# A change to a kernel

A Trainium2 kernel in raw Bass. Each change is traced through the code before it is run; then its result is given, and at the end why.

## The inputs

The reference program's inputs, by name, type and shape:

~~~text
x: float32 [8, 128, 256]
fside_S2_0: float32 [128]
ctx_2048: float32 [8, 128, 256]
mask_SxS2_bc0: bool [128, 128]
mask_BxS2_bk0: bool [8, 128]
L0_attn_Wq: float32 [256, 256]
L0_attn_Wk: float32 [256, 256]
L0_attn_Wv: float32 [256, 256]
L0_attn_Wo: float32 [256, 256]
L0_attn_bo: float32 [256]
L0_xattn_k: float32 [16, 256]
L0_ffn_shared_w1: float32 [2, 256, 176]
L0_ffn_shared_b1: float32 [2, 176]
L0_ffn_shared_w2: float32 [2, 176, 256]
L0_ffn_shared_b2: float32 [2, 256]
L0_ffn_routed_w1: float32 [16, 256, 176]
L0_ffn_routed_b1: float32 [16, 176]
L0_ffn_routed_w2: float32 [16, 176, 256]
L0_ffn_routed_b2: float32 [16, 256]
L0_ffn_centroids: float32 [16, 256]
L0_ffn_bias: float32 [16]
L1_attn_Wq: float32 [256, 256]
L1_attn_bq: float32 [256]
L1_attn_Wk: float32 [256, 256]
L1_attn_bk: float32 [256]
L1_attn_Wv: float32 [256, 256]
L1_attn_bv: float32 [256]
L1_attn_Wo: float32 [256, 256]
L1_attn_bo: float32 [256]
L1_xattn_Wq: float32 [256, 256]
L1_xattn_bq: float32 [256]
L1_xattn_Wk: float32 [64, 256]
L1_xattn_bk: float32 [64]
L1_xattn_Wv: float32 [64, 256]
L1_xattn_bv: float32 [64]
L1_xattn_Wo: float32 [256, 256]
L1_xattn_bo: float32 [256]
L1_ffn_router_w: float32 [32, 256]
L1_ffn_e_bias: float32 [32]
L1_ffn_W_gate: float32 [32, 256, 128]
L1_ffn_W_up: float32 [32, 256, 128]
L1_ffn_W_down: float32 [32, 128, 256]
L1_ffn_shared_gate: float32 [256, 256]
L1_ffn_shared_up: float32 [256, 256]
L1_ffn_shared_down: float32 [256, 256]
~~~

## The kernel

This version passes the check below. Parts that the changes do not touch are left out, as marked.

~~~python
from contextlib import ExitStack
import concourse.bass as bass
from concourse import mybir
from concourse.alu_op_type import AluOpType as ALU
ACT = mybir.ActivationFunctionType
AX = mybir.AxisListType
F32 = mybir.dt.float32
BF16 = mybir.dt.bfloat16
F16 = mybir.dt.float16
U8 = mybir.dt.uint8
U16 = mybir.dt.uint16
P = 128
B = 8
D = 256
DC = D // P
T = B * P
# ... lines 17 to 19 left out
HF = 512
NH = T // HF
CH, CI = 16, 8
NS, NR, FF, KR = 2, 16, 176, 4
NE0 = NS + NR
F0 = NE0 * FF
NB0 = -(-F0 // P)
# ... lines 27 to 33 stand in the diff
SC = SLOTS // P
SCALE1 = 2.5
ESPAN = [(0, 11), (11, 22), (22, 32)]
# ... lines 37 to 40 left out
def decoder_kernel(nc, A, out):
    ctx = ExitStack()
    with ctx:
        def sb(name, shape, dt=F32):
            return ctx.enter_context(nc.sbuf_tensor(name, shape, dt))
        sems = {}
        def S(name):
            if name not in sems:
                sems[name] = ctx.enter_context(nc.semaphore(name))
            return sems[name]
        X = sb("X", [P, B, D])
# ... lines 52 to 57 left out
        WTs = [sb(f"WT{i}", [P, 4, DC, D]) for i in range(2)]
# ... lines 59 to 63 left out
        before = sb("before", [P, P], BF16)
        onesb = sb("onesb", [P, P], BF16)
        slot_iota = sb("slot_iota", [P, CAP])
# ... lines 67 to 81 left out
        mx = sb("mx", [P, 4, 8], BF16)
# ... lines 83 to 106 left out
        attT = R2[:, 15488:15488 + 2 * D].rearrange("p (n c t) -> p n c t", n=2, c=DC)
# ... lines 108 to 143 left out
        Pm = R2[:, 0:B * SLOTS // 2].bitcast(F16).rearrange("p (b s) -> p b s", b=B)
# ... lines 145 to 148 left out
        w3 = R2[:, 15408:15408 + B * 48].bitcast(F16).rearrange("p (b e) -> p b e", b=B)
# ... lines 150 to 156 left out
        vl1 = wr0[:, 1344:1600].rearrange("p (b e) -> p b e", b=B)
# ... lines 158 to 182 left out
        t2 = pb1[:, 320:448].rearrange("p (g a) -> p g a", a=2)
        sel1 = pb1[:, 448:704].rearrange("p (b e) -> p b e", b=B)
        selb1 = pb1[:, 704:832].bitcast(BF16).rearrange("p (b e) -> p b e", b=B)
# ... lines 186 to 195 left out
        PS = ctx.enter_context(nc.psum_tensor("PS", [P, 8, 512], F32))
        def bank(i, n=512, parts=P):
            return PS[0:parts, i, 0:n]
        g_scr = nc.dram_tensor("g_scr", (NE0, T), F32, kind="Internal").ap()
        qk_scr = [nc.dram_tensor(f"qk_scr{i}", (4, D, T), F16, kind="Internal").ap() for i in range(3)]
        SELF0 = dict(n="a0", pair=pair0, LM=LMs, H=16, dv=16, upb=2, wt=0, sc=0.25, qb=0, vb=None, ob=0, KS=KSa)
        SELF1 = dict(n="a1", pair=pair1, LM=LMs, H=16, dv=16, upb=2, wt=1, sc=0.25, qb=1, vb=1, ob=2, KS=KSb)
        CROSS = dict(n="ax", LM=LMs, H=32, dv=8, upb=4, wt=0, sc=float(8.0 ** -0.5), qb=2, vb=3, ob=4, KS=KSx)
        ATTENTIONS = [SELF0, SELF1, CROSS]
        def past(c, event):
            total = 0
            for a in ATTENTIONS[:ATTENTIONS.index(c)]:
                units = a["upb"] * B
                total += {"qk_ps": 2 * 4, "qk_hi": 2 * 4, "qk": 2 * 4, "stacked": 16 * 12, "parked": 16 * 2,
                          "s": units, "st": units, "pv": units, "nT": units, "t1": units, "att": units,
                          "lm": 2 * units, "mx": 2 * units, "exp": 2 * units}.get(event, B)
            return total
        FIRST = [(SELF0, 0)]
        SECOND = [(SELF1, 0), (CROSS, CROSS_FROM)]
        def units_of(c):
            return c["upb"] * B
        def steps(run, more):
            c, start = run[-1]
            return range(start + units_of(c) + more)
        def unit_at(run, t, lag):
            for c, start in run:
                u = t - start - lag
                if 0 <= u < units_of(c):
                    return c, u
            return None, None
        def batch_at(run, t, lag):
            c, u = unit_at(run, t, lag)
# ... lines 228 to 239 stand in the diff
                return [(4 * (4 * gh + j) + 2 * rp + k, 32 * (2 * rp + k), 24, 4 * gh + j)
                        for k in range(2) for j in range(4)]
            return [(8 * (u % 2) + 2 * j + k, 64 * k, 48, 4 * (u % 2) + j) for k in range(2) for j in range(4)]
        def mask_of(c, b):
            return xmask[:, b, :] if c is CROSS else causal[:, :]
        def first_products(c, half):
            return (1, 0) if c["n"] == "a1" and half == 0 else (0, 1)
# ... lines 247 to 271 left out
        UNITS = ([(blk, half) for blk in range(NB0 - TAIL) for half in range(NH)]
                 + [(blk, half) for half in range(NH) for blk in range(NB0 - TAIL, NB0)])
        N0 = len(UNITS)
        HALF_DONE = [max(i for i in range(N0) if UNITS[i][1] == half) for half in range(NH)]
# ... lines 276 to 292 left out
        def _(sp):
            def load(dst, src, sem, **kw):
                sp.dma_start(dst, src, **kw).then_inc(S(sem), 16)
# ... lines 296 to 298 left out
            def stack_rows(scr, to, parts, c, ts, sem):
# ... lines 300 to 302 left out
                for tile in range(tiles):
                    for term, part in enumerate(parts):
                        row = pitch * tile + dv * term
                        if to is KSx:
# ... lines 307 to 309 left out
                        sp.dma_start(to[row:row + dv, :, ts], src).then_inc(S(sem), 16)
            def stack(c):
                scr = qk_scr[ATTENTIONS.index(c)]
                for half in range(NH):
                    ts = slice(half * HF, (half + 1) * HF)
                    for n, w in enumerate(first_products(c, half)):
                        sp.wait_ge(S("att_qk_hi"), past(c, "qk_hi") + 4 * half + 2 * (n + 1))
                        sp.wait_ge(S("att_qk"), past(c, "qk") + 4 * half + 2 * (n + 1))
# ... lines 318 to 324 stand in the diff
            load(Toe[:, :, :], A["toe"], "toe_loaded")
            load(CT[:, :, :], A["ctx"], "ctx_loaded")
            load(WTs[1][:, :, :, :], A["wt_a1"], "w_a1")
            sp.wait_ge(S("att_st"), 2 * B)
            load(W1[:, :, :], A["w1"], "w_e0")
            load(W2[:, :, :], A["w2"], "w_e0")
            load(b2cat[:, :], A["b2"], "b_e0")
            load(m8[:, :], A["masks"], "b_ax")
            for half in range(NH):
                ts = slice(half * HF, (half + 1) * HF)
                sp.wait_ge(S("g0T"), half + 1)
                sp.dma_start(g_scr[:, ts], g0T[:, ts]).then_inc(S("g_parked"), 16)
            sp.wait_ge(S("g_parked"), 16 * NH)
            def gates(n):
                i = GATED[n]
                ts = slice(UNITS[i][1] * HF, (UNITS[i][1] + 1) * HF)
                if n >= 4:
                    sp.wait_ge(S("hg"), n - 3)
                for e, lo, hi in gate_rows(i):
                    sp.dma_start(grow[lo:hi, n % 4, :],
                                 g_scr[e:e + 1, ts].broadcast_to([hi - lo, HF])).then_inc(S(f"grow{n % 4}"), 16)
            for n in range(4):
                gates(n)
            sp.wait_ge(S("kx_lo"), NH)
            for part in range(2):
                sp.dma_start(qk_scr[2][2 + part, 0:64, :], kx[:, part, :]).then_inc(S("kx_parked"), 16)
            sp.wait_ge(S("att_proj"), B)
            load(WTs[0][:, :, :, :], A["wt_ax"], "w_ax")
            for n in range(4, len(GATED)):
                gates(n)
            stack(SELF1)
            sp.wait_ge(S("w16_hi"), 2 * NB0)
            sp.wait_ge(S("w16_lo"), 2 * NB0)
            sp.wait_ge(S("kx_parked"), 32)
            for half in range(NH):
                stack_rows(qk_scr[2], KSx, (2, 3, 2), CROSS, slice(half * HF, (half + 1) * HF), f"kx_stacked{half}")
# ... lines 361 to 369 stand in the diff
                sp.wait_ge(S("qx_lo"), 2 * (q + 1))
                for part in range(2):
                    sp.dma_start(qk_scr[2][part, :, ts].rearrange("(c p) t -> p c t", p=P),
                                 qx[:, part, :, ts]).then_inc(S("qx_parked"), 16)
# ... lines 374 to 379 stand in the diff
            experts(10, 12)
            experts(12, 16)
            sp.wait_ge(S("gather_ps"), 1)
            experts(16, 20)
            for gr in range(NGR):
                if gr + 5 < NGR:
                    sp.wait_ge(S("y_ps"), gr + 1)
                    experts(GE * (gr + 5), GE * (gr + 6))
                sp.wait_ge(S("yp"), gr + 1)
                for p in PIECES:
                    if p[0] // GE == gr and p[0] % 4 != 3:
                        sp.dma_start(*dense(p)).then_inc(S(f"yd{gr}"), 16)
            for b in range(B):
                sp.wait_ge(S("x_updated"), 5 * B + b + 1)
                sp.dma_start(out[:, b, :], X[:, b, :]).then_inc(S("stored"), 16)
            sp.wait_ge(S("stored"), 16 * B)
        @block.gpsimd
        def _(pool):
            chain = [0]
            def link(ins):
                chain[0] += 1
                ins.then_inc(S("pool_chain"), 1)
                pool.wait_ge(S("pool_chain"), chain[0])
# ... lines 403 to 416 left out
            g.affine_select(out=ident[:, :], in_=ident[:, :], compare_op=ALU.not_equal, fill=1.0, base=0,
                            pattern=[[-1, P]], channel_multiplier=1).then_inc(S("const"), 1)
            def add_row(c, stage, b):
                pool.wait_ge(S("rows"), 16)
                pool.wait_ge(S("ln_done"), stage * B + b + 1)
                g.tensor_tensor(X[:, b, :], X[:, b, :], bbc[:, c["ob"], :], ALU.add).then_inc(S("x_biased"), 1)
            def low_part(stage, b):
                pool.wait_ge(S("xh_hi"), split_before(stage) + b + 1)
                g.tensor_tensor(high_low(stage, b, 1), xn[:, b, :], high_low(stage, b, 0),
                                ALU.subtract).then_inc(S("xh_lo"), 1)
            def weights_low(sem, n, lo, w, hi):
# ... lines 428 to 439 stand in the diff
                            pool.wait_ge(S("xmask"), 2)
                        else:
                            pool.wait_ge(S("const"), 4)
                        n = number(c, u)
                        if n >= 3:
                            pool.wait_ge(S("att_st"), n - 2)
                        for k in range(2):
                            pool.wait_ge(S("att_mx"), 2 * n + k + 1)
                            g.tensor_tensor(LMs[:, n % 3, 4 * k:4 * k + 4, :],
# ... lines 449 to 463 stand in the diff
            g.affine_select(out=identb[:, :], in_=identb[:, :], compare_op=ALU.not_equal, fill=1.0, base=0,
                            pattern=[[-1, P]], channel_multiplier=1).then_inc(S("const"), 1)
            pool.wait_ge(S("const"), 1)
            g.tensor_scalar(negidb[:, :], ident[:, :], -1.0, None, ALU.mult).then_inc(S("const"), 1)
            link(g.memset(causal[:, :], 0.0))
            g.affine_select(out=causal[:, :], in_=causal[:, :], compare_op=ALU.is_ge, fill=NEG, base=0,
                            pattern=[[-1, P]], channel_multiplier=1).then_inc(S("const"), 1)
            pool.wait_ge(S("const"), 1)
            g.tensor_copy(identh[:, :], ident[:, :]).then_inc(S("const"), 1)
            band(chgroup, chgroup[:, :].rearrange("p (a i) -> p a i", a=CH), 0, CI - 1,
                 [[-CI, CH], [0, CI]]).then_inc(S("const"), 1)
            link(g.memset(onesb[:, :], 1.0))
            g.affine_select(out=before[:, :], in_=onesb[:, :], compare_op=ALU.is_ge, fill=0.0, base=-1,
                            pattern=[[1, P]], channel_multiplier=-1).then_inc(S("const"), 1)
            g.iota(slot_iota[:, :], pattern=[[1, CAP]], base=-1000, channel_multiplier=0,
                   allow_small_or_imprecise_dtypes=True).then_inc(S("const"), 1)
# ... lines 480 to 484 left out
            for h in range(CH):
                if h >= 2:
                    pool.wait_ge(S("conv_done"), 2 * (h - 1))
                for m in range(DC):
                    v = xnT[:, m, :].rearrange("p (b c) -> p b c", b=B)[:, :, h * CI:(h + 1) * CI]
                    k = ctxT[:, m, :].rearrange("p (b c) -> p b c", b=B)[:, :, h * CI:(h + 1) * CI]
                    g.tensor_tensor(kv[:, h % 2, m, :].rearrange("p (b j i) -> p b j i", b=B, j=CI),
                                    v.unsqueeze(2).broadcast_to([P, B, CI, CI]),
                                    k.unsqueeze(3).broadcast_to([P, B, CI, CI]),
                                    ALU.mult).then_inc(S("kv_ready"), 1)
                if h % 2 == 0:
# ... lines 496 to 498 left out
                    g.tensor_tensor(ub[:, b, :], ub[:, b, :], CT[:, b, :], ALU.mult).then_inc(S("ub"), 1)
# ... lines 500 to 546 left out
        def _(act):
            s = nc.scalar
            chain = [0]
            def link(ins):
                chain[0] += 1
                ins.then_inc(S("act_chain"), 1)
                act.wait_ge(S("act_chain"), chain[0])
            def xnt(stage, b):
                act.wait_ge(S("xnT_ps"), stage * B + b + 1)
                if stage >= 2:
                    s.activation(xnT16[:, :, :, b * P:(b + 1) * P],
                                 turned(stage, b).bitcast(F16).rearrange("p (n c t) -> p n c t", n=2, c=DC),
                                 ACT.Copy).then_inc(S("xnT_ready"), 1)
                    return
                s.activation(xnT[:, :, b * P:(b + 1) * P], turned(stage, b).rearrange("p (c t) -> p c t", c=DC),
                             ACT.Copy).then_inc(S("xnT_ready"), 1)
            def high_part(stage, b):
# ... lines 564 to 567 left out
                s.activation(high_low(stage, b, 0), xn[:, b, :], ACT.Copy).then_inc(S("xh_hi"), 1)
            def weights_high(sem, hi, w):
                s.activation(hi, w, ACT.Copy).then_inc(S(sem + "_hi"), 1)
            def prepare(c, stage):
                act.wait_ge(S("small"), 16)
                i = 0
                for half in range(NH):
                    for b in range(4 * half, 4 * half + 4):
                        xnt(stage, b)
                    for w in first_products(c, half):
                        for cc in range(DC):
                            i += 1
                            act.wait_ge(S("att_qk_ps"), past(c, "qk_ps") + i)
                            s.activation(c["pair"][:, 2 * w, cc, half * HF:(half + 1) * HF], bank(2 * w + cc), ACT.Identity,
                                         bias=bcol[:, c["qb"], 2 * w + cc:2 * w + cc + 1]).then_inc(S("att_qk_hi"), 1)
# ... lines 583 to 585 left out
            def cross_keys():
                for half in range(NH):
# ... lines 588 to 590 left out
            def cross_queries(q, cc):
                act.wait_ge(S("qx_ps"), DC * q + cc + 1)
                s.activation(qx[:, 0, cc, q * 256:(q + 1) * 256], query_place(q, cc), ACT.Identity,
                             bias=bcol[:, 2, cc:cc + 1]).then_inc(S("qx_hi"), 1)
            def attention(run):
                if run is SECOND:
# ... lines 597 to 603 stand in the diff
                        weights_high("w16ax", W16ax[:, 0], WTs[0][:, 0])
                    if run is SECOND and t - CROSS_FROM in (16, 20):
# ... lines 606 to 611 stand in the diff
                        act.wait_ge(S("att_pv"), n + 1)
                        if n >= 2:
# ... lines 614 to 631 stand in the diff
                    if c:
                        n = number(c, u)
                        act.wait_ge(S("att_st"), n + 1)
                        if n >= 4:
                            act.wait_ge(S("att_pv"), n - 3)
                        for k in range(2):
# ... lines 638 to 644 stand in the diff
            act.dma_start(small[:, :], A["small"]).then_inc(S("small"), 16)
            act.dma_start(bbc[:, :, :], A["rows"]).then_inc(S("rows"), 16)
            prepare(SELF0, 0)
            attention(FIRST)
            for b in range(B):
                act.wait_ge(S("ln_done"), B + b + 1)
                s.activation(ub[:, b, :], xn[:, b, :], ACT.Copy, scale=skip[:, 0:1]).then_inc(S("xn_skip"), 1)
            def up_high(blk):
# ... lines 653 to 655 left out
                s.activation(w1s[blk % RINGW][:, 0, :, 0:m], W1[:, :, blk * P:blk * P + m],
                             ACT.Copy).then_inc(S("w16_hi"), 1)
            def down_high(blk):
                m = block_rows(blk)
                s.activation(w2s[blk % RINGW][0:m, 0, :], W2[0:m, blk, :], ACT.Copy).then_inc(S("w16_hi"), 1)
# ... lines 661 to 771 left out
        def _(dve):
            v = nc.vector
            chain = [0]
            def link(ins):
                chain[0] += 1
                ins.then_inc(S("dve_chain"), 1)
                dve.wait_ge(S("dve_chain"), chain[0])
# ... lines 779 to 783 left out
                v.tensor_tensor(x, x, src, ALU.add).then_inc(S("x_updated"), 1)
# ... lines 785 to 803 left out
            def prepare(c, half_done=None):
# ... lines 805 to 810 left out
                for half in range(NH):
# ... lines 812 to 826 left out
                    for b in range(4 * half, 4 * half + 4):
                        dve.wait_ge(S("att_v_ps"), past(c, "v_ps") + b + 1)
# ... lines 829 to 832 left out
                        else:
                            v.tensor_tensor(to, of, bbc[:, c["vb"], :].rearrange("p (h e) -> p h e", h=16),
                                            ALU.add).then_inc(S("att_v"), 1)
            def cross_keys():
                for half in range(NH):
                    ts = slice(half * HF, (half + 1) * HF)
                    dve.wait_ge(S("kx_hi"), half + 1)
                    v.scalar_tensor_tensor(kx[:, 1, ts], bank(6 + half, parts=64), bcol[0:64, 2, 2:3], kx[:, 0, ts],
                                           ALU.add, ALU.subtract).then_inc(S("kx_lo"), 1)
                dve.wait_ge(S("vx_ps"), 1)
                v.tensor_tensor(VX[:, :, :], bank(3).rearrange("p (b e) -> p b e", b=B),
                                bbc[:, 3, 0:64].unsqueeze(1).broadcast_to([P, B, 64]), ALU.add).then_inc(S("vx"), 1)
            def cross_values(part):
# ... lines 846 to 852 left out
                elif part == 2:
                    dve.wait_ge(S("b_ax"), 16)
                    v.tensor_tensor(xmask[:, :, :], mk8[:, :, :],
                                    mq8[:, :].unsqueeze(1).broadcast_to([P, B, P]), ALU.max).then_inc(S("xmask"), 1)
                else:
                    dve.wait_ge(S("xmask"), 1)
                    v.tensor_scalar(xmask[:, :, :], xmask[:, :, :], NEG, None, ALU.mult).then_inc(S("xmask"), 1)
            def cross_queries(q, cc):
                ts = slice(q * 256, (q + 1) * 256)
                dve.wait_ge(S("qx_hi"), DC * q + cc + 1)
# ... lines 863 to 870 stand in the diff
                        nb = past(c, "t2") + u // upb
                        dve.wait_ge(S("att_t1"), n + 1)
                        r = rec[:, n % 2, :].rearrange("p (j k) -> p j k", j=4)
                        if c is CROSS:
# ... lines 875 to 879 left out
                            to = att[:, nb % 2, u % 2 * P:(u % 2 + 1) * P].rearrange("p (j k d) -> p j k d", j=4, k=2)
                        if u % upb == 0 and nb >= 2:
                            dve.wait_ge(S("att_t2"), nb - 1)
# ... lines 883 to 912 stand in the diff
                        cross_values(t // 2)
            prepare(SELF0)
            attention(FIRST)
            dve.wait_ge(S("ctx_loaded"), 16)
            dve.wait_ge(S("ln_done"), 2 * B)
            def skipped(b):
                dve.wait_ge(S("skip_ps"), b + 1)
                v.tensor_tensor(wb[:, b, :], CT[:, b, :], bank(4 + b % 2, 256), ALU.mult).then_inc(S("wb_ready"), 1)
            for h in range(CH):
                for m in range(DC):
# ... lines 923 to 926 left out
                    v.tensor_tensor(z, bank(i % 4).rearrange("p (b j i) -> p b j i", b=B, j=CI),
                                    x1.unsqueeze(2).broadcast_to([P, B, CI, CI]), ALU.mult).then_inc(S("z"), 1)
                    dve.wait_ge(S("z"), i + 1)
                    v.tensor_reduce(oT[:, m, :].rearrange("p (b c) -> p b c", b=B)[:, :, h * CI:(h + 1) * CI],
                                    z, AX.X, ALU.add).then_inc(S("oT"), 1)
# ... lines 932 to 956 left out
            v.tensor_tensor(gf0[:, :, NS:NE0], gv0, gr0.unsqueeze(2).broadcast_to([P, B, NR]),
                            ALU.mult).then_inc(S("gf0"), 1)
            def gated(i):
                if i in GATED:
# ... lines 961 to 965 left out
                    v.tensor_tensor(hg[0:m, i % 3, :], hid[0:m, i % 4, :], grow[0:m, n % 4, :],
                                    ALU.mult).then_inc(S("hg"), 1)
# ... lines 968 to 975 left out
            def half_done(half):
                dve.wait_ge(S("down0"), HALF_DONE[half] + 1)
                for t in range(4):
                    flat_update(half, t)
            def flat_update(half, t):
                b = 4 * half + t
                dve.wait_ge(S("x_flat"), b + 1)
                update(b, 2, summed(half, t))
            for i in range(N0):
                gated(i)
                if i >= 1:
# ... lines 987 to 997 stand in the diff
            attention(SECOND)
            v.memset(gs1[:, :, NG1:13], NEG)
            link(v.memset(mk1[:, :, E1:36], NEG))
            dve.wait_ge(S("score1"), 1)
            link(v.tensor_tensor(sb1, rs1, ebias[:, :].unsqueeze(1).broadcast_to([P, B, E1]), ALU.add))
            pairs = sb1.rearrange("p b e -> p (b e)").rearrange("p (g a c) -> p g a c", a=2, c=2)
            v.tensor_reduce(big1, pairs, AX.X, ALU.max)
            link(v.tensor_reduce(small1, pairs, AX.X, ALU.min))
            v.tensor_tensor(t1, big1[:, :, 0], big1[:, :, 1], ALU.add)
            link(v.tensor_tensor(t2, big1, small1, ALU.add))
            link(v.tensor_tensor(t2[:, :, 0], t2[:, :, 0], t2[:, :, 1], ALU.max))
# ... lines 1009 to 1018 left out
            link(v.tensor_tensor(mk1[:, :, 0:E1].rearrange("p b (g k) -> p b g k", g=NG1),
                                 sb1.rearrange("p b (g k) -> p b g k", g=NG1),
                                 gmask1.unsqueeze(3).broadcast_to([P, B, NG1, E1 // NG1]), ALU.mult))
            for b in range(B):
                ins = v.max(m81[:, b, :], mk1[:, b, 0:E1])
            link(ins)
            link(v.memset(m81[:, :, K1:8], NEG))
            for b in range(B):
                ins = v.match_replace(out=rp1[:, b, :], in_to_replace=m81[:, b, :], in_values=mk1[:, b, :], imm_value=FAR)
# ... lines 1028 to 1049 stand in the diff
                    link(v.tensor_tensor(gt1, gt1, w3[:, :, part * E1:(part + 1) * E1], ALU.subtract))
            v.memset(su1, 0.0).then_inc(S("w3"), 1)
            link(v.memset(Xp[:, :, SLOTS:SLOTS + 24], 0.0))
            dve.wait_ge(S("gather_ps"), 1)
            for k, (e0, e1) in enumerate(ESPAN):
                v.tensor_copy(Xp[:, 1, e0 * CAP:e1 * CAP], bank(2 * k + 1, (e1 - e0) * CAP)).then_inc(S("Xp1"), 1)
            dve.wait_ge(S("slot_of"), 1)
            for hb in range(2):
# ... lines 1058 to 1063 left out
                v.tensor_reduce(wslot[:, 5 * hb:5 * hb + 5], wprod, AX.XY, ALU.add).then_inc(S("wslot"), 1)
# ... lines 1065 to 1070 left out
            for gr in range(NGR):
# ... lines 1072 to 1074 left out
                v.tensor_tensor(eh[:, gr % 2], esig[:, gr % 2],
                                bank(gr % 2).rearrange("p (a w) -> p a w", a=2)[:, :, I1:2 * I1], ALU.mult).then_inc(S("eh"), 1)
# ... lines 1077 to 1079 left out
            for k in range(SC):
                dve.wait_ge(S("y_hi"), k + 1)
                v.scalar_tensor_tensor(Y2[:, 1, k, :], Yd[:, k, :], wslot[:, k:k + 1],
                                       Y2[:, 0, k, :], ALU.mult, ALU.subtract).then_inc(S("y_lo"), 1)
# ... lines 1084 to 1087 left out
        def _(pe):
            PRODUCTS = ((0, 0), (0, 1), (1, 0))
            def mm(o_, l, r, start, stop):
                return nc.tensor.matmul(o_, l, r, start=start, stop=stop)
# ... lines 1092 to 1098 left out
            def xnt(stage, b):
# ... lines 1100 to 1103 left out
                if stage >= 2:
                    pe.wait_ge(S("xh_hi"), split_before(stage) + b + 1)
                    pe.wait_ge(S("xh_lo"), split_before(stage) + b + 1)
                    o_ = turned(stage, b).bitcast(F16).rearrange("p (n c t) -> p n c t", n=2, c=DC)
# ... lines 1108 to 1121 left out
            def prepare(c, stage):
                WT = WTs[c["wt"]]
                def queries_or_keys(half, w):
                        pe.wait_ge(S("xnT_ready"), stage * B + 4 * half + 4)
                        for cc in range(DC):
                            if half:
                                pe.wait_ge(S("att_qk"), past(c, "qk") + 4)
# ... lines 1129 to 1137 left out
                def values(half):
                    for b in range(4 * half, 4 * half + 4):
                        ring = value_ring(c, half)
                        if b >= ring:
                            pe.wait_ge(S("att_v"), past(c, "v") + b - ring + 1)
# ... lines 1143 to 1153 left out
            def cross_keys():
                pe.wait_ge(S("x_updated"), 2 * B)
                for half in range(NH):
                    for dc in range(DC):
                        ins = mm(bank(6 + half, parts=64), wkv[:, 0, dc, :], ctxT[:, dc, half * HF:(half + 1) * HF], dc == 0, dc == 1)
                    ins.then_inc(S("kx_ps"), 1)
            def cross_values():
                for b in range(B):
                    for dc in range(DC):
                        ins = mm(PS[:, 3, b * 64:(b + 1) * 64], ctxT[:, dc, b * P:(b + 1) * P], wkv[:, 1, dc, :], dc == 0, dc == 1)
                ins.then_inc(S("vx_ps"), 1)
# ... lines 1165 to 1172 stand in the diff
            def attention(run):
                def mask(c, u):
                    upb = c["upb"]
                    b, first = divmod(u, upb)
                    if c is CROSS and first == 0 and b % 2 == 0:
                        pe.wait_ge(S(f"qx_stacked{b // 2}"), 16 * 12)
                    if b % 4 == 0 and first == 0:
                        if c is CROSS:
                            pe.wait_ge(S(f"kx_stacked{b // 4}"), 16 * 12)
                        else:
                            pe.wait_ge(S(f"att_stacked{b // 4}"), past(c, "stacked") + 16 * 12)
# ... lines 1184 to 1189 left out
                    for k in range(2):
                        if n >= 1:
                            pe.wait_ge(S("att_mx"), 2 * n + k - 1)
                        mm(bank(k), identb[:, :], m_.unsqueeze(1).broadcast_to([P, 4, P]), True, False)
                def scores(c, u):
# ... lines 1195 to 1200 left out
                    ins.then_inc(S("att_s"), 1)
                def less_max(c, u):
                    n = number(c, u)
                    for k in range(2):
                        i = 2 * n + k
                        pe.wait_ge(S("att_lm"), i + 1)
# ... lines 1207 to 1220 left out
                def pv(c, u):
                    n = number(c, u)
                    b = u // c["upb"]
                    pe.wait_ge(S("att_exp"), 2 * n + 2)
                    for k in range(2):
                        for j in range(4):
                            h = unit_heads(c, u)[4 * k + j][0]
                            if c is CROSS:
                                w = 256 * b + 16 + 32 * kv_head(c, h) - 16 * k
                                ins = mm(PS[32 * j:32 * j + 32, 5, 0:P], VCz[:, w:w + 32],
                                         PTm[:, n % 4, 4 * k + j, :], k == 0, k == 1)
                            else:
                                ins = mm(PS[32 * j:32 * j + 32, 5, k * P:(k + 1) * P], VS[:, b, h, :],
                                         PTm[:, n % 4, 4 * k + j, :], True, True)
                    ins.then_inc(S("att_pv"), 1)
                c0, _ = run[0]
                pe.wait_ge(S("att_v"), past(c0, "v") + B)
                pe.wait_ge(S("att_qk"), past(c0, "qk") + 8)
                pe.wait_ge(S("const"), 5)
                products = turned_x = updates = transposed = asked = 0
                for t in steps(run, 12):
                    c, u = unit_at(run, t, 0)
# ... lines 1243 to 1248 stand in the diff
                        scores_by_key(c, u)
                    if products:
                        pe.wait_ge(S("att_nT"), products)
                    if turned_x:
                        pe.wait_ge(S("xnT_ready"), turned_x)
# ... lines 1254 to 1260 stand in the diff
                    if run is SECOND:
# ... lines 1262 to 1271 stand in the diff
                        pe.wait_ge(S("att_nT"), n + 1)
                        if n >= 1:
                            pe.wait_ge(S("att_att"), n)
# ... lines 1275 to 1281 stand in the diff
                        if updates:
                            pe.wait_ge(S("x_updated"), updates)
                        for cc in range(DC):
# ... lines 1285 to 1300 stand in the diff
            keep_busy(32)
            turn, queries_or_keys, values = prepare(SELF0, 0)
            for half in range(NH):
                turn(half)
                pe.wait_ge(S("w_a0"), 16)
                for w in first_products(SELF0, half):
                    queries_or_keys(half, w)
                values(half)
            attention(FIRST)
            pe.wait_ge(S("ctxT_loaded"), 16)
            pe.wait_ge(S("small"), 16)
            pe.wait_ge(S("const"), 6)
            pe.wait_ge(S("toe_loaded"), 16)
            for h in range(CH):
# ... lines 1315 to 1323 left out
                if h % 2 == 1:
# ... lines 1325 to 1328 left out
                    mm(bank(4 + b % 2, 256), chgroup[:, :], ub[:, b, :], True, True).then_inc(S("skip_ps"), 1)
            pe.wait_ge(S("oT"), DC * CH)
            pe.wait_ge(S("xnT_ready"), 2 * B)
            for b in range(B):
                if b >= 2:
                    pe.wait_ge(S("x_updated"), B + b - 1)
# ... lines 1335 to 1381 left out
            pe.wait_ge(S("g0T"), NH)
            pe.wait_ge(S("b_e0"), 16)
            turn, queries_or_keys, values = prepare(SELF1, 3)
            for i in range(N0):
                if i + 3 < N0:
                    up(i + 3)
                if i == 1:
                    pe.wait_ge(S("kx_lo"), NH)
# ... lines 1390 to 1397 left out
            pe.wait_ge(S("x_updated"), 3 * B)
            values(0)
            pe.wait_ge(S("att_qk"), past(SELF1, "qk") + 2)
            turn(1)
            for w in first_products(SELF1, 1):
                queries_or_keys(1, w)
            values(1)
            attention(SECOND)
            pe.wait_ge(S("xnT_ready"), 6 * B)
            pe.wait_ge(S("w16r_lo"), 2)
            for b in range(B):
# ... lines 1409 to 1414 stand in the diff
                half, ic = divmod(j, DC)
                ts = slice(half * HF, (half + 1) * HF)
# ... lines 1417 to 1434 stand in the diff
                for part in range(2):
                    for k, (e0, e1) in enumerate(ESPAN):
                        for dc in range(DC):
                            ins = mm(bank(2 * k + dc, (e1 - e0) * CAP), xs[part][:, b, dc * P:(dc + 1) * P],
                                     Pm[:, b, e0 * CAP:e1 * CAP], b == 0 and part == 0, b == B - 1 and part == 1)
            ins.then_inc(S("gather_ps"), 1)
            pe.wait_ge(S("w3"), 1)
            for k in range(SC):
                for b in range(B):
                    ins = mm(PS[:, 6 + k // 5, k % 5 * 96:(k % 5 + 1) * 96], Pm[:, b, k * P:(k + 1) * P], w3[:, b, :],
# ... lines 1445 to 1447 left out
            def turn_onehots(k):
# ... lines 1449 to 1452 left out
                o_ = PS[:, 6 + k % 2, :].bitcast(F16)
# ... lines 1454 to 1504 left out
            for b in range(B):
                o_ = bank(b, D)
# ... lines 1507 to 1512 left out
def lay_out(a):
    import numpy as np
    def wt(*ws):
# ... lines 1516 to 1553 left out
    return dict(
# ... lines 1555 to 1563 left out
        b2=np.concatenate([a["L0_ffn_shared_b2"], a["L0_ffn_routed_b2"]]),
        experts=np.concatenate([gate, up, a["L1_ffn_W_down"].transpose(1, 0, 2)], axis=2))
# ... lines 1566 to 1580 left out
~~~

## The check

Each version is built for the chip and then run in the instruction-level simulator with its race detector on. The run must end, and the outputs must be finite and agree with the reference within bounds. A version can fail by a data race, a semaphore race, a deadlock, NaN or inf, wrong values, a read of memory that it has not written, or a refusal by the build. The simulator fills memory that was never written with NaN and refuses most reads of bytes that still belong to an earlier tile.

## Change 1, to the kernel above

~~~diff
--- before.py
+++ after.py
@@ -27,7 +27,7 @@
 LAST0 = F0 - (NB0 - 1) * P
 E1, I1, NG1, TKG, K1 = 32, 128, 8, 3, 4
 TAIL = 7
-CROSS_FROM = 20
+CROSS_FROM = 18
 RINGW = 8
 CAP = -(-5 * T // (4 * E1))
 SLOTS = E1 * CAP
@@ -228,12 +228,18 @@
             if c and u % c["upb"] == c["upb"] - 1:
                 return c, u // c["upb"]
             return None, None
+        def turned_at(run, t):
+            c, b = batch_at(run, t, 9)
+            if run is FIRST or c is CROSS or (c and b < 2):
+                return c, b
+            c, b = batch_at(run, t, 10)
+            return (c, b) if c is SELF1 and b >= 2 else (None, None)
         def number(c, u):
             return past(c, "s") + u
         STAGE = {"a0": 0, "a1": 3, "ax": 4}
-        QUERIES = {15: [(0, 0)], 16: [(0, 1)], 19: [(1, 0)], 21: [(1, 1)], 23: [(2, 0)], 25: [(2, 1)], 27: [(3, 0)], 29: [(3, 1)]}
+        QUERIES = {13: [(0, 0)], 14: [(0, 1)], 18: [(1, 0)], 20: [(1, 1)], 22: [(2, 0)], 24: [(2, 1)], 26: [(3, 0)], 28: [(3, 1)]}
         def query_place(q, cc):
-            return bank(1, 256) if (q, cc) == (0, 1) else PS[:, 5, 256:512]
+            return PS[:, 5, 256:512]
         def unit_heads(c, u):
             if c is CROSS:
                 gh, rp = divmod(u % 4, 2)
@@ -318,7 +324,6 @@
                         for part in (2 * w, 2 * w + 1):
                             sp.dma_start(scr[part, :, ts].rearrange("(c p) t -> p c t", p=P),
                                          c["pair"][:, part, :, ts]).then_inc(S(f"att_parked{half}{w}"), 16)
-                    for w in first_products(c, half):
                         sp.wait_ge(S(f"att_parked{half}{w}"), past(c, "parked") + 32)
                         stack_rows(scr, (QS, c["KS"])[w], ((0, 0, 1), (2, 3, 2))[w], c, ts, f"att_stacked{half}")
             stack(SELF0)
@@ -361,9 +366,6 @@
             def experts(e0, e1):
                 gr = e0 // GE
                 sp.dma_start(weights_of(e0, e1), A["experts"][:, e0:e1, :]).then_inc(S(f"ew{gr}"), 16)
-            experts(0, 4)
-            experts(4, 8)
-            experts(8, 10)
             for q in range(4):
                 ts = slice(q * 256, (q + 1) * 256)
                 sp.wait_ge(S("qx_hi"), 2 * (q + 1))
@@ -374,6 +376,9 @@
                 sp.wait_ge(S("qx_parked"), 32 * (q + 1))
                 sp.wait_ge(S("att_st"), past(SELF1, "st") + 2 * SELF1["upb"] * (q + 1))
                 stack_rows(qk_scr[2], QS, (0, 0, 1), CROSS, ts, f"qx_stacked{q}")
+            experts(0, 4)
+            experts(4, 8)
+            experts(8, 10)
             sp.wait_ge(S("att_proj"), 2 * B)
             load(WTs[1][:, :, :, :], A["wt_s1"], "w_s1")
             sp.wait_ge(S("att_st"), past(CROSS, "st") + 4 * B)
@@ -428,12 +433,15 @@
                 pool.wait_ge(S(sem + "_hi"), n)
                 g.tensor_tensor(lo, w, hi, ALU.subtract).then_inc(S(sem + "_lo"), 1)
             def attention(run):
-                for t in steps(run, 11):
+                for t in steps(run, 9):
                     if run is SECOND and t == 8:
                         weights_low("w16ax", 1, W16ax[:, 1], WTs[0][:, 0], W16ax[:, 0])
                     if run is SECOND and t - CROSS_FROM in (18, 22):
                         w = (t - CROSS_FROM) // 4 - 4
                         weights_low("w16s1", w + 1, W16s1[:, w, 1], WTs[1][:, w], W16s1[:, w, 0])
+                    c, b = batch_at(run, t, 8)
+                    if c and c is not SELF0:
+                        low_part(STAGE[c["n"]] + 1, b)
                     c, u = unit_at(run, t, 0)
                     if c:
                         if c is CROSS:
@@ -449,15 +457,12 @@
                                             mx[:, n % 4, 4 * k:4 * k + 4].unsqueeze(2).broadcast_to([P, 4, P]),
                                             mask_of(c, u // c["upb"]).unsqueeze(1).broadcast_to([P, 4, P]),
                                             ALU.subtract).then_inc(S("att_lm"), 1)
-                    c, b = batch_at(run, t, 8)
+                    c, b = batch_at(run, t, 6)
                     if c:
                         rstd_of(STAGE[c["n"]] + 1, b)
-                    c, b = batch_at(run, t, 10)
+                    c, b = batch_at(run, t, 8)
                     if c is SELF1:
                         add_row(CROSS, 4, b)
-                    c, b = batch_at(run, t, 10)
-                    if c and c is not SELF0:
-                        low_part(STAGE[c["n"]] + 1, b)
             for b in range(0, B, 4):
                 rstd_of(0, b, 4)
             link(g.memset(identb[:, :], 0.0))
@@ -597,7 +602,7 @@
                     for half in range(NH):
                         for w in range(2):
                             act.wait_ge(S(f"att_parked{half}{w}"), past(SELF1, "parked") + 32)
-                for t in steps(run, 13):
+                for t in steps(run, 12):
                     if run is SECOND and t == 6:
                         act.wait_ge(S("w_ax"), 16)
                         act.wait_ge(S("vc"), 3)
@@ -606,6 +611,17 @@
                         w = (t - CROSS_FROM) // 4 - 4
                         act.wait_ge(S("w_s1"), 16)
                         weights_high("w16s1", W16s1[:, w, 0], WTs[1][:, w])
+                    c, b = batch_at(run, t, 6)
+                    if c:
+                        n = past(c, "t2") + b
+                        act.wait_ge(S("att_t2"), n + 1)
+                        if n >= 2:
+                            act.wait_ge(S("att_proj"), n - 1)
+                        s.activation(attT[:, n % 2, :, :], bank(6, 256).rearrange("p (c t) -> p c t", c=DC),
+                                     ACT.Copy).then_inc(S("att_attT"), 1)
+                    if run is SECOND:
+                        for q, cc in QUERIES.get(t - 1, []):
+                            cross_queries(q, cc)
                     c, u = unit_at(run, t, 5)
                     if c:
                         n = number(c, u)
@@ -614,18 +630,7 @@
                             act.wait_ge(S("att_t1"), n - 1)
                         w = P if c is CROSS else 2 * P
                         s.activation(nT[:, n % 2, 0:w], bank(5, w), ACT.Copy).then_inc(S("att_nT"), 1)
-                    if run is SECOND:
-                        for q, cc in QUERIES.get(t - 1, []):
-                            cross_queries(q, cc)
-                    c, b = batch_at(run, t, 7)
-                    if c:
-                        n = past(c, "t2") + b
-                        act.wait_ge(S("att_t2"), n + 1)
-                        if n >= 2:
-                            act.wait_ge(S("att_proj"), n - 1)
-                        s.activation(attT[:, n % 2, :, :], bank(6, 256).rearrange("p (c t) -> p c t", c=DC),
-                                     ACT.Copy).then_inc(S("att_attT"), 1)
-                    c, b = batch_at(run, t, 11 if run is FIRST else 12)
+                    c, b = turned_at(run, t - 1)
                     if c:
                         xnt(STAGE[c["n"]] + 1, b)
                     c, u = unit_at(run, t, 2)
@@ -638,7 +643,7 @@
                             s.activation(PTm[:, n % 4, 4 * k:4 * k + 4, :],
                                          bank(2 + (2 * n + k) % 3).rearrange("p (h q) -> p h q", h=4),
                                          ACT.Exp, scale=c["sc"]).then_inc(S("att_exp"), 1)
-                    c, b = batch_at(run, t, 10)
+                    c, b = batch_at(run, t, 7)
                     if c and c is not SELF0:
                         high_part(STAGE[c["n"]] + 1, b)
             act.dma_start(WTs[0][:, :, :, :], A["wt_a0"]).then_inc(S("w_a0"), 16)
@@ -863,8 +868,22 @@
                 v.scalar_tensor_tensor(qx[:, 1, cc, ts], query_place(q, cc), bcol[:, 2, cc:cc + 1], qx[:, 0, cc, ts],
                                        ALU.add, ALU.subtract).then_inc(S("qx_lo"), 1)
             def attention(run):
-                for t in steps(run, 10):
-                    c, u = unit_at(run, t, 6)
+                for t in steps(run, 8):
+                    if run is SECOND:
+                        for q, cc in QUERIES.get(t - 1, []):
+                            cross_queries(q, cc)
+                    c, u = unit_at(run, t, 0)
+                    if c:
+                        n = number(c, u)
+                        if c is not CROSS:
+                            dve.wait_ge(S("const"), 4)
+                        dve.wait_ge(S("att_s"), n + 1)
+                        if n >= 4:
+                            dve.wait_ge(S("att_lm"), 2 * (n - 3))
+                        for k in range(2):
+                            v.tensor_reduce(mx[:, n % 4, 4 * k:4 * k + 4], bank(k).rearrange("p (h k) -> p h k", h=4),
+                                            AX.X, ALU.max).then_inc(S("att_mx"), 1)
+                    c, u = unit_at(run, t, 5)
                     if c:
                         n = number(c, u)
                         upb, dv = c["upb"], c["dv"]
@@ -883,30 +902,15 @@
                         link(v.reciprocal(r, o[:, :, :, dv]))
                         v.tensor_tensor(to, o[:, :, :, 0:dv], r.unsqueeze(3).broadcast_to([P, 4, 2, dv]),
                                         ALU.mult).then_inc(S("att_att"), 1)
-                    done, b = batch_at(run, t, 8)
+                    done, b = batch_at(run, t, 6)
                     if done:
                         stage = STAGE[done["n"]]
                         dve.wait_ge(S("att_proj"), past(done, "proj") + b + 1)
                         dve.wait_ge(S("x_biased"), [0, 0, 0, 1, 2][stage] * B + b + 1)
                         add_to_x(b, PS[:, 6, 256:512])
-                    if run is SECOND:
-                        for q, cc in QUERIES.get(t - 1, []):
-                            cross_queries(q, cc)
-                    c, u = unit_at(run, t, 0)
-                    if c:
-                        n = number(c, u)
-                        if c is not CROSS:
-                            dve.wait_ge(S("const"), 4)
-                        dve.wait_ge(S("att_s"), n + 1)
-                        if n >= 4:
-                            dve.wait_ge(S("att_lm"), 2 * (n - 3))
-                        for k in range(2):
-                            v.tensor_reduce(mx[:, n % 4, 4 * k:4 * k + 4], bank(k).rearrange("p (h k) -> p h k", h=4),
-                                            AX.X, ALU.max).then_inc(S("att_mx"), 1)
-                    if done:
                         dve.wait_ge(S("x_updated"), stage * B + b + 1)
                         variance(b)
-                    c, b = batch_at(run, t, 9)
+                    c, b = batch_at(run, t, 7)
                     if c:
                         normalise(STAGE[c["n"]] + 1, b)
                     if run is SECOND and t in (1, 3, 5, 7):
@@ -987,11 +991,13 @@
                     hidden_low(i - 1)
                 if i == 2:
                     cross_keys()
-                if HALF_DONE[0] + 2 <= i < HALF_DONE[0] + 6:
+                late = i - HALF_DONE[0]
+                if late in (2, 3):
                     dve.wait_ge(S("down0"), HALF_DONE[0] + 1)
-                    flat_update(0, i - HALF_DONE[0] - 2)
-                if i == HALF_DONE[0] + 6:
-                    for b in range(4):
+                    for t in range(2 * late - 4, 2 * late - 2):
+                        flat_update(0, t)
+                if late in (5, 6):
+                    for b in range(2 * late - 10, 2 * late - 8):
                         normalise(3, b)
             hidden_low(N0 - 1)
             prepare(SELF1, half_done)
@@ -1028,22 +1034,22 @@
             link(ins)
             link(v.tensor_tensor(sel1, rp1[:, :, 0:E1], mk1[:, :, 0:E1], ALU.not_equal))
             v.tensor_copy(selb1, sel1).then_inc(S("selb1"), 1)
+            dve.wait_ge(S("rank_ps"), 1)
+            link(v.scalar_tensor_tensor(vl1.rearrange("p b e -> p (b e)"), sel1.rearrange("p b e -> p (b e)"), -1000.0,
+                                        bank(3, B * E1), ALU.mult, ALU.add))
+            dve.wait_ge(S("att_proj"), 3 * B)
+            for b in range(B):
+                v.tensor_tensor(Pm[:, b, :].rearrange("p (e c) -> p e c", e=E1),
+                                vl1[:, b, :].unsqueeze(2).broadcast_to([P, E1, CAP]),
+                                slot_iota[:, :].unsqueeze(1).broadcast_to([P, E1, CAP]),
+                                ALU.is_equal).then_inc(S("Pm"), 1)
+            dve.wait_ge(S("Pm"), B)
             link(v.tensor_tensor(gt1, sel1, rs1, ALU.mult))
             link(v.tensor_reduce(su1, gt1, AX.X, ALU.add))
             link(v.tensor_scalar(su1, su1, 1e-20, None, ALU.add))
             link(v.reciprocal(rc1, su1))
             link(v.tensor_tensor(gt1, gt1, rc1.unsqueeze(2).broadcast_to([P, B, E1]), ALU.mult))
             link(v.tensor_scalar(gt1, gt1, SCALE1, None, ALU.mult))
-            dve.wait_ge(S("rank_ps"), 1)
-            link(v.scalar_tensor_tensor(vl1.rearrange("p b e -> p (b e)"), sel1.rearrange("p b e -> p (b e)"), -1000.0,
-                                        bank(3, B * E1), ALU.mult, ALU.add))
-            dve.wait_ge(S("att_proj"), 3 * B)
-            for b in range(B):
-                v.tensor_tensor(Pm[:, b, :].rearrange("p (e c) -> p e c", e=E1),
-                                vl1[:, b, :].unsqueeze(2).broadcast_to([P, E1, CAP]),
-                                slot_iota[:, :].unsqueeze(1).broadcast_to([P, E1, CAP]),
-                                ALU.is_equal).then_inc(S("Pm"), 1)
-            dve.wait_ge(S("Pm"), B)
             for part in range(3):
                 link(v.tensor_copy(w3[:, :, part * E1:(part + 1) * E1], gt1))
                 if part < 2:
@@ -1165,8 +1171,6 @@
             def cross_queries(q, cc):
                 pe.wait_ge(S("w16ax_lo"), 1)
                 pe.wait_ge(S("xnT_ready"), 4 * B + 2 * (q + 1))
-                if (q, cc) == (0, 1):
-                    pe.wait_ge(S("att_mx"), 2 * past(CROSS, "s"))
                 ins = three(query_place(q, cc), lambda n, dc: W16ax[:, n, dc, cc * P:(cc + 1) * P],
                             lambda n, dc: xnT16[:, n, dc, q * 256:(q + 1) * 256])
                 ins.then_inc(S("qx_ps"), 1)
@@ -1243,6 +1247,16 @@
                     if c:
                         mask(c, u)
                         scores(c, u)
+                    c, b = batch_at(run, t, 6)
+                    if c:
+                        pe.wait_ge(S("att_attT"), transposed)
+                        if updates:
+                            pe.wait_ge(S("x_updated"), updates)
+                        n = past(c, "t2") + b
+                        for cc in range(DC):
+                            ins = mm(PS[:, 6, 256:512], attT[:, n % 2, cc, :], WTs[c["wt"]][:, 3, cc, :], cc == 0, cc == 1)
+                        ins.then_inc(S("att_proj"), 1)
+                        updates = STAGE[c["n"]] * B + b + 1
                     c, u = unit_at(run, t, 2)
                     if c:
                         less_max(c, u)
@@ -1254,7 +1268,7 @@
                     if asked:
                         pe.wait_ge(S("qx_hi"), asked)
                         pe.wait_ge(S("qx_lo"), asked)
-                    c, b = batch_at(run, t, 10 if run is FIRST else 11)
+                    c, b = turned_at(run, t)
                     if c:
                         xnt(STAGE[c["n"]] + 1, b)
                         turned_x = (STAGE[c["n"]] + 1) * B + b + 1
@@ -1262,10 +1276,6 @@
                         for q, cc in QUERIES.get(t, []):
                             cross_queries(q, cc)
                             asked = DC * q + cc + 1
-                    c, u = unit_at(run, t, 4)
-                    if c:
-                        pv(c, u)
-                        products = number(c, u) + 1
                     c, u = unit_at(run, t, 5)
                     if c:
                         n = number(c, u)
@@ -1275,7 +1285,11 @@
                         for k in range(1 if c is CROSS else 2):
                             ins = tr(PS[:, 7, k * P:(k + 1) * P], nT[:, n % 2, k * P:(k + 1) * P])
                         ins.then_inc(S("att_t1"), 1)
-                    c, b = batch_at(run, t, 6)
+                    c, u = unit_at(run, t, 4)
+                    if c:
+                        pv(c, u)
+                        products = number(c, u) + 1
+                    c, b = batch_at(run, t, 5)
                     if c:
                         n = past(c, "t2") + b
                         pe.wait_ge(S("att_att"), past(c, "att") + c["upb"] * (b + 1))
@@ -1285,16 +1299,6 @@
                             ins = tr(PS[:, 6, cc * P:(cc + 1) * P], att[:, n % 2, cc * P:(cc + 1) * P])
                         ins.then_inc(S("att_t2"), 1)
                         transposed = n + 1
-                    c, b = batch_at(run, t, 7)
-                    if c:
-                        pe.wait_ge(S("att_attT"), transposed)
-                        if updates:
-                            pe.wait_ge(S("x_updated"), updates)
-                        n = past(c, "t2") + b
-                        for cc in range(DC):
-                            ins = mm(PS[:, 6, 256:512], attT[:, n % 2, cc, :], WTs[c["wt"]][:, 3, cc, :], cc == 0, cc == 1)
-                        ins.then_inc(S("att_proj"), 1)
-                        updates = STAGE[c["n"]] * B + b + 1
                     if not any(unit_at(run, t, lag)[0] for lag in range(4)):
                         keep_busy(3, 4)
             pe.wait_ge(S("const"), 1)
@@ -1409,6 +1413,15 @@
                 ins = three(PS[:, 2, b * E1:(b + 1) * E1], lambda n, dc: xnT16[:, n, dc, b * P:(b + 1) * P],
                             lambda n, dc: rw16[:, n, dc, :])
             ins.then_inc(S("score1_ps"), 1)
+            def ranks():
+                pe.wait_ge(S("selb1"), 1)
+                pe.wait_ge(S("const"), 8)
+                for b in range(B):
+                    o_ = PS[:, 3, b * E1:(b + 1) * E1]
+                    for b2 in range(b):
+                        mm(o_, onesb[:, :], selb1[:, b2, :], b2 == 0, False)
+                    ins = mm(o_, before[:, :], selb1[:, b, :], b == 0, True)
+                ins.then_inc(S("rank_ps"), 1)
             WT = WTs[1]
             pe.wait_ge(S("w_s1"), 16)
             for j in range(NH * DC):
@@ -1417,18 +1430,12 @@
                 if j >= 2:
                     pe.wait_ge(S("s_up"), j - 1)
                 for w in range(2):
+                    if (j, w) == (NH * DC - 1, 1):
+                        ranks()
                     pe.wait_ge(S("w16s1_lo"), w + 1)
                     ins = three(bank(4 + 2 * (j % 2) + w), lambda n, dc: W16s1[:, w, n, dc, ic * P:(ic + 1) * P],
                                 lambda n, dc: xnT16[:, n, dc, ts])
                 ins.then_inc(S("s_ps"), 1)
-            pe.wait_ge(S("selb1"), 1)
-            pe.wait_ge(S("const"), 8)
-            for b in range(B):
-                o_ = PS[:, 3, b * E1:(b + 1) * E1]
-                for b2 in range(b):
-                    mm(o_, onesb[:, :], selb1[:, b2, :], b2 == 0, False)
-                ins = mm(o_, before[:, :], selb1[:, b, :], b == 0, True)
-            ins.then_inc(S("rank_ps"), 1)
             pe.wait_ge(S("s_up"), NH * DC)
             for b in range(B):
                 pe.wait_ge(S("Pm"), b + 1)
~~~

### Trace

1. The diff, in order.
- `CROSS_FROM` 20→18. New `turned_at`. `QUERIES` retimed to t=13,14,18,20,…,28. `query_place` is always bank 5, columns 256:512.
- SP: `stack` stacks each w right after parking it. `experts(0,4)` to `experts(8,10)` move behind the query stacking.
- Pool: `low_part` at lag 8, ahead of LM. `rstd_of` at 6, `add_row` at 8.
- ACT: the attT copy moves to lag 6 at the front, then `cross_queries`, then nT, then `xnt`. `high_part` at lag 7.
- DVE: queries and the max reduce first, t1 use at lag 5, x update at 6, normalise at 7. `flat_update`/`normalise(3)` are grouped in pairs. Pm is built before gt1.
- PE: projection at lag 6 near the front, t1 before `pv`, t2 at lag 5. The bank 1 wait on `att_mx` is gone. `ranks()` moves inside the shared-expert loop.

2. `turned_at` by hand, SECOND. SELF1 b=0,1 end at u=1,3, so lag 9 gives t=10,12. For b=2..7, u=5..15 with lag 10 gives t=15,17,19,21,23,25. CROSS b=0 ends at u=3, so t=18+3+9=30, then every fourth t. No t is lost or doubled. The last CROSS one falls at lag 9 inside `steps(run, 12)`, and ACT takes it one t later, also inside 12. Closed.

3. Are the query inputs ready? `pe.wait_ge(S("xnT_ready"), 4 * B + 2 * (q + 1))`: q=0 needs turns at 10 and 12, evacuated at ACT t=11 and 13. The first query is at PE t=13, and ACT reaches that `xnt` without needing the query. q=1 at 18 needs turns 15,17; q=2 at 22 needs 19,21; q=3 at 26 needs 23,25. CROSS unit 0 at t=18 needs `qx_stacked0`, fed by queries at 13,14 and by `att_st` SELF1 count 4. No cycle.

4. Pipeline cycle test, middle trip t. PE projection (lag 6) waits `att_attT`. ACT copies it first in t, after t2 that PE issued in t-1. DVE at lag 6 waits for that projection. t2 at lag 5 waits `att_att` of lag 5; DVE makes it in t from t1, which PE issues earlier in t. `t1` waits `att_nT`, made by ACT in t from `att_pv` of t-1. Pool `rstd_of` at 6 feeds DVE normalise at 7; ACT high part at 7, Pool low part at 8, PE turn at 9 or later. Pool `add_row` at 8 waits `ln_done` of lag 7. No wait points forward in a circle. DVE runs `steps(run, 8)` with lag 7, Pool 9 with lag 8. Closed.

5. Bank 6: t2 writes columns 0:256, the projection 256:512. t2 carries `if updates: pe.wait_ge(S("x_updated"), updates)`, so DVE has left the bank before PE writes the other columns. The projection waits `att_attT`. Both orders survive. The columns are disjoint, so the t2 wait serves the whole bank, the rule the Trainium skill gives in "PSUM — Partial Sum Buffer": engines must be kept apart by bank and quadrant, not by address.

6. Bank 5: `pv` writes 0:256 (or 0:128), ACT reads `bank(5, w)` for nT, and queries use 256:512. PE before writing a query has `att_nT >= products`, `qx_hi` and `qx_lo >= asked`, so what follows earlier reads is ordered. What of `pv` issued after the query in the same t?
- PE t=13: `cross_queries(0,0)` with `ins.then_inc(S("qx_ps"), 1)`, then t1 for u=8, then `pv` for u=9 into `PS[32*j:32*j+32, 5, k*P:(k+1)*P]`.
- ACT t=14: is there a batch at lag 6? u=8 is even with upb 2, so no `att_t2` wait. Next is `cross_queries`: `act.wait_ge(S("qx_ps"), DC*q + cc + 1)` = 1, then the read of `PS[:, 5, 256:512]`.
- The last ACT waits in t=13 are for nT (`att_pv` of t=12), `xnt` (`xnT_ps` of the turn at PE t=12) and exp at lag 2 (`att_st` for u=11, incremented before the query). `high_part` at lag 7 has u=6, no batch.
So nothing ACT waited on covers `pv` of t=13. PE's `pv` waits `att_exp`, long met, and `qx_hi` only for earlier queries (`asked` was 0 when tested in t=13).

7. Did the old order cover it? There ACT ran nT first, with `act.wait_ge(S("att_pv"), n + 1)` for the `pv` of the previous t, then the query read. `att_pv` comes from the last matmul of `pv`, so it was complete. The move removes exactly this order. The same gap is open at PE t=22: query (2,0), then `pv` of CROSS unit 0 (22-18-4=0), while ACT t=23 has no lag 6 batch. At t=14, 18 and 20 the lag 6 batch wait on `att_t2` covers `pv`, since t2 follows it on PE.

8. A second pair in bank 5: after `qx_hi`, DVE reads `query_place` for `qx_lo`, while ACT goes on to nT and reads `bank(5, w)`. ACT does not wait for `qx_lo`, and DVE does not wait for `att_nT` first. The two reads are unordered on the same bank. The skill's PSUM page counts ACT read with DVE read as a collision as well. In the old order nT was read before `qx_hi` was signalled.

9. `xnt` keeps its place behind nT on ACT. The location of `turned` is left out.

10. SP: each w is parked and then stacked before the other one is parked; PE makes the products without waiting on stacking. The experts' loads move later, so reuse of their memory is not made earlier. Closed as far as printed.

11. `flat_update` pairs: late=2 gives t=0,1 and late=3 gives t=2,3; late=5 gives b=0,1 and late=6 gives b=2,3. All four are covered, updates before normalise.

12. `ranks()` runs once, at j=3, w=1. It waits `selb1`, whose DVE chain depends on `score1`, not on `s_ps` of j=3. Bank 3 is apart from banks 4 to 7. Pm before gt1: `vl1` sits at `wr0[:, 1344:1600]`; the places of gt1 and rs1 are left out, so no claim is made there.

13. Weighing: indices, counts and waits close, and no deadlock appears. The fault met first is in bank 5 at SECOND t=13/14: PE `pv` writing against ACT's query read, with no semaphore between them, and with it the ACT/DVE read pair. The columns are disjoint, so values need not change; the failure depends on the bank being checked as a unit, which the t2 wait of step 5 suggests. The forecast is a PSUM bank conflict reported as a data race.

Verdict before the run: it fails with a data race (chance of passing: 30 in 100).

### Result

The version failed with a data race.

~~~text
PsumBankConflict: PSUM bank conflict (core 0): Activation READ(PS) and the earlier PE WRITE(PS) both use PSUM bank 5, partitions 0-31, and nothing orders them: the earlier instruction is PE instruction #2404 and engine Activation is only synchronized with PE instructions through #2397.
Prior Instruction I-7553 :  PE Matmult out=[dt.float32@PS_set+2688:[[4096, 32], [1, 128]]] in=[dt.float32@R2_set+1536:[[16384, 128], [1, 128]], dt.float32@VP_set+2336:[[4096, 128], [1, 32]]] start_tensor_calc=True stop_tensor_calc=True tile_size=(128, 32) tile_position=(0, 0) 
Current Instruction I-2130 : ACT Activation wait:S[qx_ps]>=1 out=[dt.float16@CT_set:[[4096, 128], [1, 256]]] in=[dt.float32@PS_set+2816:[[4096, 128], [1, 256]], dt.float32@small_set+9:[[438, 128], [1, 1]], 1, 0] func=ActivationFunctionType.Identity  update:S[qx_hi]++1
~~~

## Trying a fix

Steps 6 to 8 found this: I-7553, PE #2404, is the `pv` write at +2688, bank 5; I-2130 is ACT's query read at +2816 behind `qx_ps>=1`, synchronized only through #2397. ACT must take `att_pv` first, as nT does; that order also separates the `qx_lo` read.

~~~diff
--- before.py
+++ after.py
@@ -620,7 +620,4 @@
                         s.activation(attT[:, n % 2, :, :], bank(6, 256).rearrange("p (c t) -> p c t", c=DC),
                                      ACT.Copy).then_inc(S("att_attT"), 1)
-                    if run is SECOND:
-                        for q, cc in QUERIES.get(t - 1, []):
-                            cross_queries(q, cc)
                     c, u = unit_at(run, t, 5)
                     if c:
@@ -631,4 +628,7 @@
                         w = P if c is CROSS else 2 * P
                         s.activation(nT[:, n % 2, 0:w], bank(5, w), ACT.Copy).then_inc(S("att_nT"), 1)
+                    if run is SECOND:
+                        for q, cc in QUERIES.get(t - 1, []):
+                            cross_queries(q, cc)
                     c, b = turned_at(run, t - 1)
                     if c:
~~~

nT waits for the previous trip's `pv` before the query is read, and DVE follows through `qx_hi`. PE waits for `qx_lo` before its next `pv`, so the following nT is ordered too. The query issued at t=20 has no `pv` behind it. No count changes and no circular wait appears. The remaining risk is a fault hidden behind this one, in left-out buffer places, such as rs1 or gt1 against the earlier Pm. Chance of passing: 77 in 100.

The patched version failed with a data race.

~~~text
RaceCondition: Single-core race (core 0)
WRITE(VP) without proper synchronization with prior op READ(VP) which is DVE instruction #740, but this WRITE is only synchronized with DVE instructions through #739. The current op is SDMA packets on HWDGE queue of SP (qSPDynamicHW) engines 0,1,2,3,4,5,6,7,8,9,10,11,12,13,14,15 (#245 on engine 0).
Prior Instruction I-4244 : DVE TensorTensor wait:S[Pm]>=8 out=[dt.float32@wr0_set+1088:[[2064, 128], [1, 256]]] in=[dt.float32@VP_set+1472:[[4096, 128], [1, 256]], dt.float32@wr0_set:[[2064, 128], [1, 256]]] op=AluOpType.mult  update:S[dve_chain]++1
Current Instruction I-391 :  SP DMACopy wait:S[gather_ps]>=1 out=[dt.float32@VP_set:[[4096, 128], [1, 3072]]] in=[dt.float32@in_experts_dram_set+12288:[[24576, 128], [1, 3072]]] queue=qSPDynamicHW mode=Copy oob_is_err=True cce_op=AluOpType.bypass single_packet=False ant_dge_precooked=True  update:S[ew4]+=16
~~~

### A second try, on top of the first

The bank 5 fault is gone; another one, which it hid, now shows. I-4244, DVE #740, is `gt1 = sel1 * rs1` behind `Pm>=8`: it reads VP_set+1472, 256 wide, and writes wr0_set+1088. I-391 is `experts(16, 20)`, which overwrites VP_set from 0 for 3072 behind `gather_ps>=1`. PE's gather waits for each `Pm`, so it vouches for DVE only through the last one, #739. The change moved the product below `dve.wait_ge(S("Pm"), B)`, out of that cover. `sel1` must be read before `Pm` is signalled. Moving the product alone supplies this, through its `link` wait, and also covers its read of `rs1`; the rest of the gate chain can stay late. A longer wait on SP would protect VP only.

~~~diff
--- before.py
+++ after.py
@@ -1035,4 +1035,5 @@
             link(v.tensor_tensor(sel1, rp1[:, :, 0:E1], mk1[:, :, 0:E1], ALU.not_equal))
             v.tensor_copy(selb1, sel1).then_inc(S("selb1"), 1)
+            link(v.tensor_tensor(gt1, sel1, rs1, ALU.mult))
             dve.wait_ge(S("rank_ps"), 1)
             link(v.scalar_tensor_tensor(vl1.rearrange("p b e -> p (b e)"), sel1.rearrange("p b e -> p (b e)"), -1000.0,
@@ -1045,5 +1046,4 @@
                                 ALU.is_equal).then_inc(S("Pm"), 1)
             dve.wait_ge(S("Pm"), B)
-            link(v.tensor_tensor(gt1, sel1, rs1, ALU.mult))
             link(v.tensor_reduce(su1, gt1, AX.X, ALU.add))
             link(v.tensor_scalar(su1, su1, 1e-20, None, ALU.add))
~~~

The product finishes before `vl1` and every `Pm`, so `gather_ps` covers its reads before the DMA into VP. gt1 at wr0_set+1088 to 1344 ends where `vl1` begins, so holding it across the `Pm` build is safe, as in the passing kernel. No semaphore count changes and no circular wait appears. The main risk is `rc1`, whose place is left out: it is still used after `Pm`, and another early overwrite could reach it. Chance of passing: 82 in 100.

The patched version passed the check.

The last run confirms both hunks together; the run before it shows that the first alone takes the bank 5 report away. Neither was run on a chip. They cure both faults and give up two moves: the query ahead of nT, and the gate product behind `Pm`. "ACT must take `att_pv` first" is too strong for the reported pair, since `pv` ahead of the query on PE would order it through `qx_ps`; the two reads of step 8 would still be unordered. So is "must be read before `Pm` is signalled": SP waiting for `w3` orders it too. Such a wait would not protect VP only, as the second try says: it stands ahead of every later load that SP issues. The `rc1` risk was a guess at left-out lines. No further place shows.

## Why change 1 failed

First fault: the message states the rule, same bank, same partitions, no order; the Trainium skill's PSUM page agrees. Before the change, nT's `act.wait_ge(S("att_pv"), n + 1)` stood ahead of the query on ACT. A chip would be harmed if the two overlap: the page measures the error and wrong read data even at disjoint columns.

Second fault: a DMA that overwrites memory has to be ordered after every read of it. Of DVE's work, `sp.wait_ge(S("gather_ps"), 1)` passes on only what PE itself had waited for. Before the change the gate product stood ahead of `Pm` in DVE's linked chain, so that wait covered it.

The trace in hindsight. Steps 6 and 7 decided the first fault, with the right pair and the right lost wait.

Step 7: "At t=14, 18 and 20 the lag 6 batch wait on `att_t2` covers `pv`". At t=20 there is no `pv`: SELF1 would need u=16 and CROSS u=-2. Its list of gaps, 13 and 22, also omits 24 and 28, where ACT t=25 and 29 have CROSS u=1 and 5 at lag 6, no batch.

Step 13: "values need not change". On a chip, colliding reads return wrong data at disjoint columns too.

Step 8's ACT/DVE read pair was real by the code, though no run reported it. The patched version lacks it, since nT precedes `qx_hi`.

Steps 9, 10 and 12 rested on left-out lines. Step 10 did not ask whether `gather_ps` still implied that the gate product was finished, and step 12, which saw `Pm` move ahead of gt1, asked only about places. That was the second fault.

To carry over. When a PSUM access is moved ahead of other work on the same engine, list the waits it used to inherit, and check every other engine's access to that bank in the same 32-partition quadrants, at any column, that only those waits ordered. When work is moved behind a signal, look for whoever took that signal, even through another engine, as proof that the work was finished.
